# A change to a kernel

A Trainium2 kernel in raw Bass. Each change is traced through the code before it is run; then its result is given, and at the end why.

## The inputs

The reference program's inputs, by name, type and shape:

~~~text
x: float32 [2048, 512]
adj: float32 [2048, 2048]
L0_gnn_rel_pair_index: int32 [10000, 2]
L0_gnn_Wq: float32 [512, 512]
L0_gnn_bq: float32 [512]
L0_gnn_Wk: float32 [512, 512]
L0_gnn_bk: float32 [512]
L1_gnn_W_seq: float32 [512, 512]
L1_gnn_a1: float32 [32]
L1_gnn_a2: float32 [32]
L1_gnn_W_out: float32 [512, 512]
L1_gnn_b_out: float32 [512]
~~~

## The kernel

This version passes the check below. Parts that the changes do not touch are left out, as marked.

~~~python
from collections import namedtuple
from contextlib import ExitStack
import concourse.bass as bass
from concourse import mybir
F32 = mybir.dt.float32
BF16 = mybir.dt.bfloat16
I32 = mybir.dt.int32
U32 = mybir.dt.uint32
U8 = mybir.dt.uint8
U16 = mybir.dt.uint16
F8 = mybir.dt.float8e4
ALU = mybir.AluOpType
ACT = mybir.ActivationFunctionType
AX = mybir.AxisListType
P = 128
N = 2048
D = 512
NT = N // P
KT = D // P
EPS = 1e-5
NREL = 1500
ET = -(-NREL // P)
NE = ET * P
E = 10000
EP = 125
EC = E // EP
PLANES = 3
HA = 8
DK = D // HA
CH = NE // 512
BIG = float(2.0 ** 100)
DIAG = 1e-7
HB = 16
# ... lines 34 to 39 left out
NEAR = 2.0
SIGNS = 0x80808080
# ... lines 42 to 47 stand in the diff
    return k + ET if k < NU else k - NU
Programs = namedtuple("Programs", "sync gpsimd vector scalar tensor")
class FirstLayer:
    def __init__(self, nc, c, area_a, area_b, late, keep):
        sb = lambda name, shape, dt=F32: c.enter_context(nc.sbuf_tensor(f"f_{name}", shape, dt))
        sem = lambda name: c.enter_context(nc.semaphore(f"f_{name}"))
        self.qk = area_a[:, :].rearrange("p (w k j) -> p w k j", w=2, k=KT)
        self.rest = area_b[:, 0:NT * D].rearrange("p (t d) -> p t d", t=NT)
        self.tail = area_b[:, NT * D:].bitcast(BF16).rearrange("p (t d) -> p t d", t=NT)
        self.ex = area_b[:, :].rearrange("p (h j) -> p h j", h=HA)
        self.adjn = keep[:, :].bitcast(F8).rearrange("p (r j) -> p r j", r=ADJ_RING)
        words = NE // 4
# ... lines 60 to 72 stand in the diff
        self.chunk = [self.chunk0] + [region[:, at + D * i:at + D * (i + 1)].bitcast(F8).rearrange("p (j i) -> p j i", i=P)
                                      for i in range(2)]
        at += 2 * D
        self.xt = [region[:, at + D * i:at + D * (i + 1)] for i in range(3)]
# ... lines 77 to 86 stand in the diff
        self.nu, self.own, self.c0, self.c1 = (sb(name, [P, NU]) for name in ("nu", "own", "c0", "c1"))
        self.chunk0_ready = sem("chunk0")
        self.minus_big = sb("minus_big", [P, 1])
# ... lines 90 to 95 left out
        self.joined, self.cleared, self.marked, self.nbr_ready, self.low_ready, self.big_set = (
            sem("joined"), sem("cleared"), sem("marked"), sem("nbr"), sem("low"), sem("big_set"))
    def upper(self, words):
        return words.bitcast(BF16).rearrange("p (c w) -> p c w", w=2)[:, :, 1]
# ... lines 100 to 106 left out
        it = tile_at(k)
        pool.dma_start(self.adjn[:, k % ADJ_RING, :], io["adj"][it * P:(it + 1) * P, :]).then_inc(self.adj_in[k % ADJ_RING], 16)
    def scatter(self, pool, t, lo, hi):
        for e in range(lo, hi):
# ... lines 111 to 114 left out
            else:
                pool.wait_ge(self.plane_zero[plane], 16)
# ... lines 117 to 122 stand in the diff
    def join_planes(self, dve, r):
        rel = self.rel[r % 2]
        dve.wait_ge(self.rel_in[r % 2], 16 * PLANES * (r // 2 + 1))
        for i in range(1, PLANES):
            if i > 1:
                dve.wait_ge(self.joined, (PLANES - 1) * r + i - 1)
            dve.tensor_tensor(rel[:, 0, :].bitcast(U32), rel[:, 0, :].bitcast(U32), rel[:, i, :].bitcast(U32),
                              ALU.bitwise_or).then_inc(self.joined, 1)
    def mark_related(self, dve, r):
# ... lines 132 to 150 stand in the diff
    sem = lambda name: c.enter_context(nc.semaphore(name))
    wnat = f.wnat
# ... lines 153 to 164 stand in the diff
    x_in = [sem(f"s1_x_in{i}") for i in range(NT // CX)]
    w_in = [sem(f"s1_w_in{i}") for i in range(2)]
# ... lines 167 to 170 left out
    turned, copied, parted = sem("s1_turned"), sem("s1_copied"), f.parted
    bias_ready, proj, biased_out = sem("s1_b8"), f.proj, f.biased_out
    consts, consts_e, counted, own_ready, chain_u, adj_turned = (sem("s1_consts"), sem("s1_consts_e"), sem("s1_counted"),
                                                                 f.own_ready, sem("s1_chain"), sem("s1_adj_turned"))
    Q, K = 0, 1
    turns = ([("w", K, k) for k in range(KT)] + [("h", 0, i) for i in range(4)] + [("w", Q, k) for k in range(KT)]
# ... lines 177 to 296 left out
    def scalar(act):
        def norm(i):
# ... lines 299 to 302 left out
            for j in range(CX * i, CX * (i + 1)):
                act.activation(h[:, j, :], h[:, j, :], ACT.Relu, bias=nmr[:, j:j + 1],
                               scale=rstd[:, j:j + 1]).then_inc(h_ready, 1)
        def biased(lo, hi):
            for g in range(lo, hi):
                w, dt, ch = groups[g]
                act.wait_ge(proj, g + 1)
                act.activation(f.qk[:, w, dt, ch * 512:(ch + 1) * 512], ps[:, 4 + g % 4, :], ACT.Identity,
                               bias=bias8[:, dt:dt + 1] if w == Q else bias[:, 1, dt:dt + 1],
                               scale=DK ** -0.5 if w == Q else 1.0).then_inc(biased_out, 1)
# ... lines 313 to 331 left out
        for q in range(4):
            act.wait_ge(adj_turned, q + 1)
            act.activation(f.chunk0[:, 4 * q:4 * q + 4, :], ps[:, q, :].rearrange("p (j i) -> p j i", j=4), ACT.Copy,
                           scale=NEAR, saturate=False).then_inc(f.chunk0_ready, 1)
# ... lines 336 to 377 left out
def bank_rounds():
    def adj(*ks):
        return [("adj", k, q) for q in range(4) for k in ks if k < NT]
    def turns(n, *ms):
        return [("w", n - 1, m) for m in ms if 1 <= n <= ET]
    order = adj(1, NU) + adj(2, 3) + [("h", 0)] + adj(NU + 1) + [("proj", 0), ("one", -1), ("h", 1)] + adj(NU + 2)
# ... lines 384 to 393 stand in the diff
    sem = lambda name: c.enter_context(nc.semaphore(f"s2_{name}"))
    h = t["h"]
    Q, K = 0, 1
    qk, adjn, low, ex = f.qk, f.adjn, f.low, f.ex
    W, WT, chunk, xt, wseq, h2, h2T, sq = f.W, f.WT, f.chunk, f.xt, f.wseq, f.h2, f.h2T, f.sq
# ... lines 399 to 404 left out
    e1 = sb("e1", [P, 2, HA])
    z = sb("z", [P, HA])
    rz = sb("rz", [P, HA])
# ... lines 408 to 440 stand in the diff
        @block.sync
        def _(sp):
# ... lines 443 to 452 left out
            def store_chunk(k):
                sp.wait_ge(*((evicted, no["adj", k, 3] + 1) if k else (f.chunk0_ready, 4)))
                sp.dma_start(t["adj_chunks"][tile_at(k)], chunk[place(k)][:, :, :].rearrange("p j i -> p (j i)")
                             ).then_inc(chunk_out[place(k)], 16)
# ... lines 457 to 466 stand in the diff
            sp.dma_start(wseq[:, :, :], io["L1_gnn_W_seq"].rearrange("(t p) n -> p t n", p=P)).then_inc(wseq_in, 16)
            for i, a in enumerate((io["L1_gnn_a1"], io["L1_gnn_a2"])):
# ... lines 469 to 486 left out
            load_related(2)
# ... lines 488 to 493 stand in the diff
                if n + 4 < ET:
                    load_related(n + 4)
                if n + 1 < DIRECT:
                    store_seq(n + 1)
                if n + 5 < NT:
# ... lines 499 to 504 stand in the diff
                        sp.wait_ge(chunk_out[i], 16 * sum(place(k) == i for k in range(NT)))
                    for i in range(0, NT, 4):
                        sp.dma_start(t["adjT"][:, i:i + 4, :, :].rearrange("p t j i -> p t (j i)"),
# ... lines 508 to 515 stand in the diff
            for d, j in enumerate(DMA_FAR):
# ... lines 517 to 522 left out
        def _(pool):
            def load_adj(k):
                last = k - ADJ_RING
# ... lines 526 to 532 stand in the diff
            for e, k in LATE_LOADS.items():
                f.scatter(pool, t, done, e)
                if k == ADJ_RING:
# ... lines 536 to 540 left out
                done = e
            f.scatter(pool, t, done, EC)
# ... lines 543 to 549 stand in the diff
            count = [0]
            def begin_round(*key):
                assert no[key] == count[0], (key, count)
# ... lines 553 to 581 left out
            def gather(u, piece):
# ... lines 583 to 586 left out
                for i in range(6 * piece, 6 * piece + 6):
                    j, part = i // 3, i % 3
                    moving = (f.upper(h[:, j, :]), f.upper(f.rest[:, j, :]), f.tail[:, j, :])[part]
                    last = pe.matmul(ps[:, 7, :], chunk[place(u)][:, j, :], moving, start=(i == 0), stop=(i == 3 * NT - 1))
                if piece == 7:
                    last.then_inc(agg, 1)
            def gather_f32(m, blocks=(0, 1)):
                if m == 0:
# ... lines 595 to 603 stand in the diff
                                        W[r % 2][:, (2 * m + b) * P:(2 * m + b + 1) * P], t["ident"][:, :])
# ... lines 605 to 613 stand in the diff
                begin_round("one", n)
# ... lines 615 to 618 left out
                for k in range(KT):
# ... lines 620 to 632 stand in the diff
                if n == 0:
                    gather_f32(m, blocks)
                elif n <= ET:
                    aggregate(n - 1, m, blocks)
# ... lines 637 to 642 left out
            def project_part(k, lo, hi):
                turned = h2T if k < NT - 1 else last_hT
# ... lines 645 to 653 left out
            def turn_last_h():
# ... lines 655 to 666 stand in the diff
                pe.wait_ge(f.parted, 2 * NT)
# ... lines 668 to 689 left out
            def step(n):
                r, ka = n - 1, n + NU + 3
                turned, scored, chunked = 0 <= r < ET, n + 1 < ET, ka < NT
                if turned:
# ... lines 694 to 699 stand in the diff
                add_blocks(n, 0, (1,))
                if turned:
                    turn_w(r, 2)
# ... lines 703 to 717 left out
                if turned:
                    turn_w(r, 5)
                add_blocks(n, 4, (0,))
# ... lines 721 to 765 stand in the diff
                aggregate(r, 5)
                begin_round("proj", ET + 2)
# ... lines 768 to 782 left out
        def _(act):
            def copy_adj(k, q):
# ... lines 785 to 799 stand in the diff
                if 1 <= n < ET:
                    copy_w(n - 1, 1)
                act.wait_ge(written, no["one", n] + 1)
                act.activation(t["sc"][:, :, :, it], ps[:, 6, 2 * P:2 * P + 2 * HB].rearrange("p (i h) -> p i h", i=2),
                               ACT.Copy).then_inc(evicted, 1)
# ... lines 805 to 815 stand in the diff
            def relu(k):
# ... lines 817 to 819 left out
                act.activation(negmean[:, :], t["mv"][:, tile_at(k), 0:1], ACT.Copy, scale=-1.0).then_inc(negated, 1)
                act.wait_ge(negated, k + 1)
                if k:
                    act.wait_ge(written, no["h", k - 1] + 1)
                act.activation(h2[:, :], xt[k % 3][:, :], ACT.Relu, bias=negmean[:, 0:1]).then_inc(h2_ready, 1)
            def copy_h(k):
# ... lines 826 to 840 stand in the diff
                b = r % 2
                act.wait_ge(masked, HA * r + hd + 1)
                act.activation(ex[:, hd, 0:NREL], ex[:, hd, 0:NREL], ACT.Exp, bias=negm[:, b, hd:hd + 1], scale=-1.0,
                               accum_out=zs[:, b, hd:hd + 1]).then_inc(exped, 1)
# ... lines 845 to 882 left out
            def step(n):
                r, ka = n - 1, n + NU + 3
                turned, scored, chunked = 0 <= r < ET, n + 1 < ET, ka < NT
# ... lines 886 to 911 left out
                if scored:
                    exp(n + 1, 3)
                if turned:
# ... lines 915 to 931 stand in the diff
                    edges(n + 1)
                    exp(n + 1, 7)
            def last_steps():
                copy_w(ET - 2, 0).then_inc(evicted, 1)
# ... lines 936 to 965 stand in the diff
                heads.weights(act)
            front()
            for n in range(ET - 1):
                step(n)
# ... lines 970 to 982 stand in the diff
                                          a12[:, i, None, :].to_broadcast([P, HB, DH]), ALU.mult).then_inc(w12_prod, 1)
                        dve.wait_ge(w12_prod, m + 1)
                        dve.reduce_sum(w12[:, k, i * HB:(i + 1) * HB], prod, AX.X).then_inc(w12_ready, 1)
            def finish_unrelated(u):
                x = xt[u % 3]
                dve.wait_ge(agg, u + 1)
                dve.wait_ge(x_in[u % 3], 16 * (u // 3 + 1))
                dve.scalar_tensor_tensor(x[:, :], ps[:, 7, :], c0[:, u:u + 1], x[:, :], ALU.mult, ALU.add).then_inc(based, 1)
# ... lines 991 to 1000 stand in the diff
                if k:
                    dve.wait_ge(measured, 2 * k)
                dve.bn_stats(stats[:, :], xt[k % 3][:, :]).then_inc(measured, 1)
                dve.wait_ge(measured, 2 * k + 1)
                dve.bn_aggr(t["mv"][:, tile_at(k), :], stats[:, :]).then_inc(measured, 1)
            def clear(r):
# ... lines 1007 to 1016 stand in the diff
                                         ALU.add).then_inc(fac, 1)
                dve.wait_ge(fac, links + 1)
                dve.tensor_tensor(z[:, :], z[:, :], e1[:, b, :], ALU.add).then_inc(fac, 1)
# ... lines 1020 to 1023 left out
                dve.scalar_tensor_tensor(re[:, 0, :], rz[:, :], 1.0 / HA, e0[:, b, :], ALU.mult, ALU.mult,
                                         accum_out=cd[:, 0:1]).then_inc(fac, 1)
                dve.scalar_tensor_tensor(re[:, 1, :], rz[:, :], 1.0 / HA, e1[:, b, :], ALU.mult, ALU.mult,
# ... lines 1027 to 1034 stand in the diff
                dve.wait_ge(*((added, (HA - 1) * r + hd) if hd else (diag_added, r + 1)))
                dve.scalar_tensor_tensor(w, ex[:, hd, 0:NREL], r8[:, hd:hd + 1], w, ALU.mult, ALU.add
                                         ).then_inc(added if hd < HA - 1 else w_ready, 1)
            def mask(r, hd):
                dve.wait_ge(scores, HA * r + hd + 1)
                dve.wait_ge(f.low_ready, r + 1)
                if r:
# ... lines 1042 to 1053 stand in the diff
                finish_unrelated(1)
                measure(1)
# ... lines 1056 to 1068 left out
            def step(n):
# ... lines 1070 to 1081 left out
                    measure(n + 2)
                add_diagonal(n)
# ... lines 1084 to 1095 stand in the diff
            for i, j in enumerate(NEAR_TILES):
                dve.tensor_scalar(t["nadjT"][:, i, :].bitcast(U32).rearrange("p (t i) -> p t i", t=NT),
                                  t["adjT"][:, :, j, :].bitcast(U32), SIGNS, None, ALU.bitwise_xor).then_inc(t["lasting"], 1)
# ... lines 1099 to 1104 left out
            dve.wait_ge(measured, 2 * NT)
            dve.tensor_scalar(t["rstd"][:, 0, :], t["mv"][:, :, 1], EPS, None, ALU.add).then_inc(deviation, 1)
# ... lines 1107 to 1113 stand in the diff
    def __init__(self, nc, c, t, ps, keep):
        sem = lambda name: c.enter_context(nc.semaphore(f"s3_{name}"))
        self.t, self.ps = t, ps
        words = HB * NT
# ... lines 1118 to 1122 left out
        at = 8 * words + 2 * NT
# ... lines 1124 to 1127 left out
        self.scale = keep[:, at:at + 2 * NT].rearrange("p (k j) -> p k j", k=2)
        at += 2 * NT
        self.peak, self.warm, self.shift = (keep[:, at + i:at + i + 1] for i in range(3))
        self.consts, self.scored, self.scaled, self.topped, self.top_turned, self.peaked, self.top_all = (
            sem(n) for n in ("consts", "scored", "scaled", "topped", "top_turned", "peaked", "top_all"))
        self.chain, self.warmed, self.expd, self.sT_psum, self.sT_ready, self.rows_out = (
            sem(n) for n in ("chain", "warmed", "expd", "sT_psum", "sT", "rows_out"))
    def place(self, chunk, rows):
        flat = [c[:, :, :].rearrange("p j i -> p (j i)").bitcast(F32) for c in chunk]
        words = HB * NT
        self.sc = flat[1].rearrange("p (i h j) -> p i h j", i=2, h=HB)
        self.wexp = flat[2].rearrange("p (i h j) -> p i h j", i=2, h=HB)
        self.d, self.u = (flat[0][:, i * words:(i + 1) * words].rearrange("p (h j) -> p h j", h=HB) for i in range(2))
        self.s1T = rows[:, 0:2 * P].rearrange("p (g i) -> p g i", g=2)
        self.m = rows[:, 2 * P:2 * P + words].rearrange("p (h j) -> p h j", h=HB)
# ... lines 1143 to 1159 left out
    def vector(self, dve):
        t, ps, sc, d, u, m, wexp = self.t, self.ps, self.sc, self.d, self.u, self.m, self.wexp
        rstd = t["rstd"][:, 0, :]
# ... lines 1163 to 1199 left out
    def exps(self, act):
        act.wait_ge(self.chain, 1)
        for k, slope in ((0, 1.0), (1, SLOPE)):
            act.activation(self.t["e"][:, k, :, :].rearrange("p t h -> p h t"), self.d[:, :, :], ACT.Exp, bias=self.shift[:, 0:1],
                           scale=slope).then_inc(self.expd, 1)
# ... lines 1205 to 1209 left out
        ps, ident = self.ps, self.t["ident"]
# ... lines 1211 to 1226 left out
DMA_FAR = (0, 1, 3, 8, 9, 11, 12)
VECTOR_FAR = tuple(j for j in FAR if j not in POOL_FAR + DMA_FAR)
TURN = (2, 0, 4, 1, 5, 6, 3, 7, 10, 8, 9, 13, 14, 11, 15, 12)
# ... lines 1230 to 1232 left out
def stage4(nc, c, io, t, s, ps, output):
    sb = lambda name, shape, dt=F32: c.enter_context(nc.sbuf_tensor(f"s4_{name}", shape, dt))
    sem = lambda name: c.enter_context(nc.semaphore(f"s4_{name}"))
# ... lines 1236 to 1238 left out
    upper = tmp[:, :, :, :].bitcast(BF16).rearrange("p s j (c w) -> p s j c w", w=2)[:, :, :, :, 1]
# ... lines 1240 to 1246 left out
    value, rest, split, packed = sem("value"), sem("rest"), sem("split"), sem("packed")
# ... lines 1248 to 1251 left out
    summed, scaled, joined, inverse = sem("summed"), sem("scaled"), sem("joined"), sem("inverse")
# ... lines 1253 to 1479 left out
class Output:
    def __init__(self, nc, c, io, out, t, ps, area_h):
        sb = lambda name, shape, dt=F32: c.enter_context(nc.sbuf_tensor(name, shape, dt))
        sem = lambda name: c.enter_context(nc.semaphore(name))
        self.t, self.out, self.ps, self.area_h = t, out, ps, area_h
# ... lines 1485 to 1487 left out
        self.x_in = [sem(f"s5_x_in{i}") for i in range(4)]
        self.y_out, self.turned, self.turned_out, self.proj, self.biased, self.low, self.expd, self.added, self.done = (
            sem(f"s5_{n}") for n in ("y_out", "turned", "turned_out", "proj", "biased", "low", "expd", "added", "done"))
# ... lines 1491 to 1520 left out
        for it in range(1, NT):
# ... lines 1522 to 1547 left out
        for it in range(NT):
# ... lines 1549 to 1559 left out
        def exp(it):
            b = it % 2
            act.wait_ge(self.low, it + 1)
            act.activation(self.e[b][:, :], self.e[b][:, :], ACT.Exp).then_inc(self.expd, 1)
        copy(0)
        copy(1)
        for it in range(NT):
# ... lines 1567 to 1570 left out
        for it in range(NT):
# ... lines 1572 to 1574 left out
def build(nc, io, out, kind="Internal"):
# ... lines 1576 to 1581 left out
    with ExitStack() as c:
# ... lines 1583 to 1586 left out
        ps = c.enter_context(nc.psum_tensor("psum", [P, 8, 512], F32))
# ... lines 1588 to 1592 left out
        t["rstd"] = c.enter_context(nc.sbuf_tensor("rstd", [P, 2, NT], F32))
        t["mv"] = c.enter_context(nc.sbuf_tensor("mv", [P, NT, 2], F32))
        t["sc"] = c.enter_context(nc.sbuf_tensor("scores", [P, 2, HB, NT], F32))
        area_a, area_b = (c.enter_context(nc.sbuf_tensor(f"area_{n}", [P, 2 * KT * NE], F32)) for n in "ab")
        late = c.enter_context(nc.sbuf_tensor("late", [P, max((2 * PLANES + 5) * NE // 4, 2 * KT * D)], F32))
# ... lines 1598 to 1600 left out
        keep = c.enter_context(nc.sbuf_tensor("keep", [P, ADJ_RING * N // 4], F32))
# ... lines 1602 to 1637 left out
~~~

## The check

Each version is built for the chip and then run in the instruction-level simulator with its race detector on. The run must end, and the outputs must be finite and agree with the reference within bounds. A version can fail by a data race, a semaphore race, a deadlock, NaN or inf, wrong values, a read of memory that it has not written, or a refusal by the build. The simulator fills memory that was never written with NaN and refuses most reads of bytes that still belong to an earlier tile.

## Change 1, to the kernel above

~~~diff
--- before.py
+++ after.py
@@ -42,6 +42,7 @@
 ADJ_RING = 5
 REL = 0x38
 NU = NT - ET
+AG = ET // 2
 PLANE = (0,) + tuple(i % PLANES for i in range(EC - 1))
 LATE_LOADS = {60: ADJ_RING, 74: ADJ_RING + 1}
 def tile_at(k):
@@ -60,13 +61,13 @@
         self.rel = [late[:, i * PLANES * words:(i + 1) * PLANES * words].bitcast(U8).rearrange("p (i j) -> p i j", i=PLANES)
                     for i in range(2)]
         self.low = [late[:, (2 * PLANES + 2 * i) * words:(2 * PLANES + 2 * i + 2) * words].bitcast(BF16) for i in range(2)]
-        self.scored = late[:, (2 * PLANES + 4) * words:(2 * PLANES + 5) * words].bitcast(F8)
+        last = (2 * PLANES + 4) * words
         self.wnat = [late[:, i * KT * D:(i + 1) * KT * D].rearrange("p (k d) -> p k d", k=KT) for i in range(2)]
         self.chunk0 = sb("chunk0", [P, NT, P], F8)
         region = sb("region", [P, 20 * D])
         self.wT = [region[:, i * KT * D:(i + 1) * KT * D].rearrange("p (k d) -> p k d", k=KT) for i in range(2)]
         self.hT = region[:, 8 * D:20 * D].rearrange("p (k j) -> p k j", k=KT)
-        self.W = [region[:, i * N:(i + 1) * N] for i in range(2)]
+        self.W = [region[:, i * N:i * N + NE] for i in range(2)]
         at = 8 * D
         self.WT = [region[:, at + 2 * P * i:at + 2 * P * (i + 1)].rearrange("p (b i) -> p b i", b=2) for i in range(2)]
         at += 4 * P
@@ -77,10 +78,18 @@
         at += 3 * D
         self.wseq = region[:, at:at + KT * D].rearrange("p (k d) -> p k d", k=KT)
         at += KT * D
-        self.sq = [region[:, at + D * i:at + D * (i + 1)] for i in range(2)]
+        self.sq = region[:, at:at + D]
+        at += D
+        self.far_rest = [region[:, i * N + NE:(i + 1) * N].bitcast(BF16).rearrange("p (t d) -> p t d", t=2) for i in range(2)]
+        self.far_tails = region[:, at:at + D].bitcast(BF16).rearrange("p (t d) -> p t d", t=2)
+        self.far_tail = [self.far_tails[:, 0, :], self.far_tails[:, 1, :],
+                         late[:, last:last + D // 2].bitcast(BF16), sb("far_tail", [P, D], BF16)[:, :]]
+        far_chunk = [late[:, last + D // 2:last + D // 2 + P].bitcast(F8), sb("far_chunk", [P, 4 * P], F8)[:, :]]
+        self.far_chunk = [c.rearrange("p (j i) -> p j i", j=4) for c in far_chunk]
         self.h2 = sb("h2", [P, D])
         self.h2T = sb("h2T", [P, KT, P])
         self.zero = self.h2[:, 0:NE // 4].bitcast(I32)
+        self.begin_words = self.h2T[:, :, :].rearrange("p k i -> p (k i)")[:, 2 * EC:]
         self.pairs = self.h2T[:, :, :].rearrange("p k i -> p (k i)")[:, 0:2 * EC].bitcast(I32).rearrange("p (c s) -> p c s", s=2)
         self.parted, self.proj, self.biased_out, self.own_ready = sem("parted"), sem("proj"), sem("biased"), sem("own")
         self.negd, self.diag, self.eu = sb("negd", [P, 1]), sb("diag", [P, 1]), sb("eu", [P, 2])
@@ -117,6 +126,8 @@
             pool.indirect_dma_start(t["rel_planes"][plane].rearrange("i (j o) -> (i j) o", o=1),
                                     bass.IndirectOffsetOnAxis(ap=self.flat[0:EP, e:e + 1], axis=0),
                                     self.ones[0:EP, 0:1], None).then_inc(self.related[plane], 16)
+    def scored(self, r):
+        return self.rel[r % 2][:, 0, :].bitcast(F8)
     def clear_diagonal(self, dve, t, r):
         own = self.adjn[:, (r + NU) % ADJ_RING, r * P:(r + 1) * P].bitcast(U32)
         dve.tensor_tensor(own, own, t["offdiag8"][:, :].bitcast(U32), ALU.bitwise_and).then_inc(self.cleared, 1)
@@ -132,19 +143,17 @@
         near = self.adjn[:, (r + NU) % ADJ_RING, 0:NE].bitcast(U32)
         dve.wait_ge(self.joined, (PLANES - 1) * (r + 1))
         dve.wait_ge(self.cleared, r + 1)
-        if r:
-            dve.wait_ge(self.low_ready, r)
-        dve.tensor_tensor(self.scored.bitcast(U32), self.rel[r % 2][:, 0, :].bitcast(U32), near,
-                          ALU.bitwise_and).then_inc(self.marked, 1)
+        scored = self.scored(r).bitcast(U32)
+        dve.tensor_tensor(scored, scored, near, ALU.bitwise_and).then_inc(self.marked, 1)
         dve.wait_ge(self.marked, r + 1)
-        dve.tensor_tensor(near, near, self.scored.bitcast(U32), ALU.bitwise_xor).then_inc(self.nbr_ready, 1)
+        dve.tensor_tensor(near, near, scored, ALU.bitwise_xor).then_inc(self.nbr_ready, 1)
     def first_low(self, dve):
         dve.wait_ge(self.marked, 1)
-        dve.tensor_scalar(self.low[0][:, 0:NREL], self.scored[:, 0:NREL], BIG, -BIG, ALU.mult, ALU.add).then_inc(self.low_ready, 1)
+        dve.tensor_scalar(self.low[0][:, 0:NREL], self.scored(0)[:, 0:NREL], BIG, -BIG, ALU.mult, ALU.add).then_inc(self.low_ready, 1)
     def make_low(self, act, it):
         act.wait_ge(self.marked, it + 1)
         act.wait_ge(self.big_set, 1)
-        act.activation(self.low[it % 2][:, 0:NREL], self.scored[:, 0:NREL], ACT.Identity, bias=self.minus_big[:, 0:1],
+        act.activation(self.low[it % 2][:, 0:NREL], self.scored(it)[:, 0:NREL], ACT.Identity, bias=self.minus_big[:, 0:1],
                        scale=BIG).then_inc(self.low_ready, 1)
 def stage1(nc, c, io, t, s, ps, f):
     sb = lambda name, shape, dt=F32: c.enter_context(nc.sbuf_tensor(name, shape, dt))
@@ -153,12 +162,10 @@
     wT, hT, zero, rel = f.wT, f.hT, f.zero, f.pairs
     bias = sb("s1_bias", [P, 2, KT])
     bias8 = sb("s1_bias8", [P, KT])
-    stats = sb("s1_stats", [P, NT, 6])
-    mv = sb("s1_mv", [P, NT, 2])
-    std = sb("s1_std", [P, NT])
-    rstd = sb("s1_rstd", [P, NT])
-    nmr = sb("s1_nmr", [P, NT])
-    junk = sb("s1_junk", [P, P], BF16)
+    stats = f.begin_words[:, 0:6 * NT].rearrange("p (t s) -> p t s", t=NT)
+    mv = f.begin_words[:, 6 * NT:8 * NT].rearrange("p (t s) -> p t s", t=NT)
+    std, rstd, nmr = (f.begin_words[:, (8 + i) * NT:(9 + i) * NT] for i in range(3))
+    junk = f.begin_words[:, 11 * NT:11 * NT + P // 2].bitcast(BF16)
     nn, zu, rzu, cu, co = (sb(f"s1_{name}", [P, NU]) for name in ("nn", "zu", "rzu", "cu", "co"))
     h = t["h"]
     CX = 4
@@ -384,10 +391,10 @@
     for n in range(ET - 1):
         quarter = adj(n + NU + 3) or [None] * 4
         order += turns(n, 0) + [("proj", n + 1), ("one", n)] + turns(n, 2) + [quarter[0]] + turns(n, 3, 4) + [quarter[1]]
-        order += turns(n, 5) + [quarter[2]] + turns(n, 6) + [quarter[3]] + turns(n, 7) + [("h", n + 2)]
-    order += turns(ET - 1, 0) + [("proj", ET), ("one", ET - 1)] + turns(ET - 1, 2, 3, 4, 5, 6) + [("h", ET + 1)]
-    order += turns(ET - 1, 7) + [("proj", ET + 1), ("one", ET)] + turns(ET, 6, 7, 0, 1, 2, 3) + [("h", ET + 2)]
-    order += turns(ET, 4, 5) + [("one", ET + 1), ("proj", ET + 2), ("proj", ET + 3)]
+        order += turns(n, 5) + [quarter[2], quarter[3], ("h", n + 2)]
+    order += turns(ET - 1, 0) + [("proj", ET), ("one", ET - 1)] + turns(ET - 1, 2, 3, 4, 5) + [("h", ET + 1)]
+    order += [("proj", ET + 1), ("one", ET)] + turns(ET, 0, 1, 2, 3, 4) + [("h", ET + 2)]
+    order += turns(ET, 5) + [("one", ET + 1), ("proj", ET + 2), ("proj", ET + 3)]
     return {key: i for i, key in enumerate(key for key in order if key)}
 def stage2(nc, c, io, t, s, ps, f, heads, begin):
     sb = lambda name, shape, dt=F32: c.enter_context(nc.sbuf_tensor(f"s2_{name}", shape, dt))
@@ -408,33 +415,39 @@
     r8 = sb("r8", [P, HA])
     re = sb("re", [P, 2, HA])
     cd = sb("cd", [P, 2])
+    half = sb("half", [P, 2])
     stats = sb("stats", [P, 6])
     negmean = sb("negmean", [P, 1])
     c0, c1, diag = f.c0, f.c1, f.diag
     x_in = [sem(f"x_in{i}") for i in range(3)]
     y_out = [sem(f"y_out{i}") for i in range(3)]
     chunk_out = [sem(f"chunk_out{i}") for i in range(3)]
-    seq_out = [sem(f"seq_out{i}") for i in range(2)]
+    seq_out = sem("seq_out")
     wseq_in, a_in = sem("wseq_in"), sem("a_in")
     scores, masked, exped, rowsum, efac = sem("scores"), sem("masked"), sem("exped"), sem("rowsum"), sem("efac")
     fac, w_started, diag_added, added, w_ready = (sem("fac"), sem("w_started"), sem("diag_added"), sem("added"),
                                                   sem("w_ready"))
     written, evicted, agg, based, summed = sem("written"), sem("evicted"), sem("agg"), sem("based"), sem("summed")
+    far_in = sem("far_in")
+    far_summed = sem("far_summed")
     measured, negated, h2_ready = sem("measured"), sem("negated"), sem("h2")
     w12_prod, w12_ready, deviation = sem("w12_prod"), sem("w12"), sem("deviation")
-    last_turned, last_copied, last_scores, last_scored = (sem(f"last_{n}") for n in ("turned", "copied", "scores", "scored"))
+    last_psum, last_copied = sem("last_psum"), sem("last_copied")
     last_hT = W[0][:, 0:D].rearrange("p (k i) -> p k i", k=KT)
     PAIRS = HA // 2
     PLACE = {0: 0, 1: 1, 2: 0, 3: 2, NU: 2, NU + 1: 1, NU + 2: 2}
     ORDER = (0, 1, NU, 2, 3) + tuple(range(NU + 1, NT))
     GROUPS = 6 * KT
     DIRECT = NT - 3
+    LINKS = 6
     no = bank_rounds()
-    heads.place(chunk, sq[0])
+    heads.place(chunk, sq)
     def place(k):
         return PLACE[k] if k in PLACE else (k + 2) % 3
     def stored(k):
         return sum(place(x) == place(k) for x in ORDER[:ORDER.index(k)])
+    def far_bank(r):
+        return 7 if r < ET - 2 else r - ET + 3
     def turned_round(r, m):
         return no["one", r + 1] if m == 1 and r < ET - 1 else no["w", r, m]
     with nc.Block() as block:
@@ -457,10 +470,22 @@
             def store_seq(k):
                 it = tile_at(k)
                 sp.wait_ge(evicted, no["proj", k] + 1)
-                sp.dma_start(t["seq_rows"][it * P:(it + 1) * P, :], sq[k % 2][:, :]).then_inc(seq_out[k % 2], 16)
+                sp.dma_start(t["seq_rows"][it * P:(it + 1) * P, :], sq[:, :]).then_inc(seq_out, 16)
+            def load_far(i):
+                k = NU - 1 + i
+                sp.wait_ge(chunk_out[place(k)], 16 * (stored(k) + 1))
+                if i:
+                    sp.wait_ge(far_in, 16 * i)
+                if i >= 2:
+                    sp.wait_ge(far_summed, i - 1)
+                else:
+                    sp.wait_ge(f.proj, GROUPS)
+                sp.dma_start(f.far_chunk[i % 2], t["adj_chunks"][tile_at(k)][:, ET * P:].rearrange("p (j i) -> p j i", j=4)
+                             ).then_inc(far_in, 16)
             def load_related(r):
                 if r >= 2:
-                    sp.wait_ge(f.marked, r - 1)
+                    sp.wait_ge(f.low_ready, r - 1)
+                    sp.wait_ge(f.nbr_ready, r - 1)
                 f.load_related(sp, t, r)
             begin.sync(sp)
             sp.wait_ge(f.proj, GROUPS)
@@ -488,6 +513,8 @@
             store_seq(0)
             store_chunk(NU + 2)
             load_related(3)
+            load_far(0)
+            load_far(1)
             for n in range(NT - 2):
                 if n:
                     store_x(n + 2)
@@ -499,6 +526,8 @@
                     load_x(n + 5)
                 if n + NU + 3 < NT:
                     store_chunk(n + NU + 3)
+                if n + 2 <= ET:
+                    load_far(n + 2)
                 if n == ET - 2:
                     sp.wait_ge(scores, HA * ET)
                     for i in range(3):
@@ -508,8 +537,7 @@
                                      t["adj_chunks"][i:i + 4].rearrange("t p c -> p t c")).then_inc(t["adjT_in"], 16)
                 if n == ET - 1:
                     sp.wait_ge(w_ready, ET)
-                    for i in range(2):
-                        sp.wait_ge(seq_out[i], 16 * len(range(i, DIRECT, 2)))
+                    sp.wait_ge(seq_out, 16 * DIRECT)
                     for lo, hi in ((0, 3), (3, 6), (6, DIRECT - NU), (ET, NT)):
                         sp.dma_start(t["seq"][:, lo:hi, :], t["seq_rows"][lo * P:hi * P, :].rearrange("(t p) d -> p t d", p=P)
                                      ).then_inc(t["seq_in"], 16)
@@ -526,7 +554,7 @@
                 if last < NU:
                     pool.wait_ge(evicted, no["adj", last, 3] + 1)
                 else:
-                    pool.wait_ge(w_started, last - NU + 1)
+                    pool.wait_ge(w_started, 2 * (last - NU + 1))
                 f.load_adj(pool, io, k)
             begin.gpsimd(pool)
             done = 10 + 4 * ADJ_RING
@@ -543,7 +571,7 @@
             pool.wait_ge(f.rel_in[0], 16 * PLANES)
             for k in range(NU + 3, NT):
                 load_adj(k)
-            pool.wait_ge(w_started, ET)
+            pool.wait_ge(w_started, 2 * ET)
             heads.gpsimd(pool)
         @block.tensor
         def _(pe):
@@ -595,9 +623,30 @@
                     pe.wait_ge(based, NU - 1)
                 for b in blocks:
                     j = 2 * m + b
-                    last = pe.matmul(ps[:, 7, :], W[1][:, j * P:(j + 1) * P], h[:, j, :], start=(j == 0), stop=(j == NT - 1))
-                if m == HA - 1:
+                    if j == ET - 1:
+                        sum_far(0, 7, False)
+                    last = pe.matmul(ps[:, 7, :], W[1][:, j * P:(j + 1) * P], h[:, j, :], start=(j == 0), stop=(j == ET - 1))
+                if j == ET - 1:
                     last.then_inc(agg, 1)
+            def sum_far(i, bank, alone):
+                pe.wait_ge(far_in, 16 * (i + 1))
+                if i == 0:
+                    pe.wait_ge(f.parted, 2 * NT + 5)
+                for b in range(NT - ET):
+                    moving = (f.upper(h[:, ET + b, :]), f.far_rest[b // 2][:, b % 2, :], f.far_tail[b])
+                    for part in range(3):
+                        first, final = b == 0 and part == 0, b == NT - ET - 1 and part == 2
+                        last = pe.matmul(ps[:, bank, :], f.far_chunk[i % 2][:, b, :], moving[part],
+                                         start=alone and first, stop=alone and final)
+                last.then_inc(far_summed, 1)
+            def unrelated(r):
+                if r == 0:
+                    pe.wait_ge(based, NU)
+                elif r < ET - 2:
+                    pe.wait_ge(summed, NU + r)
+                else:
+                    pe.wait_ge(masked, HA * ET)
+                sum_far(r + 1, far_bank(r), True)
             def turn(r, m):
                 for b in range(2):
                     last = pe.transpose(ps[:, 6, b * P:(b + 1) * P],
@@ -605,9 +654,7 @@
                 return last
             def turn_w(r, m):
                 begin_round("w", r, m)
-                if r == ET - 1 and m == 6:
-                    pe.wait_ge(w_started, ET)
-                elif m == 0:
+                if m == 0:
                     pe.wait_ge(w_ready, r + 1)
                 turn(r, m).then_inc(written, 1)
             def turn_one_and_scores(n):
@@ -620,13 +667,14 @@
                     last = pe.matmul(ps[:, 6, 2 * P:2 * P + 2 * HB], h2T[:, k, :], w12[:, k, :], start=(k == 0), stop=(k == KT - 1))
                 last.then_inc(written, 1)
             def aggregate(r, m, blocks=(0, 1)):
-                order = tuple(range(HA)) if r < ET - 1 else (6, 7, 0, 1, 2, 3, 4, 5)
-                if m == order[0] and r < ET - 1:
-                    pe.wait_ge(*((summed, NU + r) if r else (based, NU)))
+                if m == 0 and blocks[0] == 0 and r < ET - 2:
+                    pe.wait_ge(based, NU + r + 1)
+                if m == 0 and blocks[0] == 0 and r == ET - 2:
+                    pe.wait_ge(summed, NU + r)
                 pe.wait_ge(evicted, turned_round(r, m) + 1)
                 for b in blocks:
                     last = pe.matmul(ps[:, 7 if r < ET - 1 else 0, :], WT[m % 2][:, b, :], h[:, 2 * m + b, :],
-                                     start=(m == order[0] and b == 0), stop=(m == order[-1] and b == 1))
+                                     start=(m == 0 and b == 0), stop=(m == AG - 1 and b == 1))
                 if blocks[-1] == 1:
                     last.then_inc(agg, 1)
             def add_blocks(n, m, blocks=(0, 1)):
@@ -655,12 +703,12 @@
                 pe.wait_ge(h2_ready, NT)
                 for b in range(KT):
                     last = pe.transpose(ps[:, 4, b * P:(b + 1) * P], h2[:, b * P:(b + 1) * P], t["ident"][:, :])
-                last.then_inc(last_turned, 1)
+                last.then_inc(last_psum, 1)
             def score_last():
                 pe.wait_ge(last_copied, 1)
                 for k in range(KT):
                     last = pe.matmul(ps[:, 5, 0:2 * HB], last_hT[:, k, :], w12[:, k, :], start=(k == 0), stop=(k == KT - 1))
-                last.then_inc(last_scores, 1)
+                last.then_inc(last_psum, 1)
             def front():
                 begin.tensor(pe)
                 pe.wait_ge(f.biased_out, GROUPS)
@@ -694,6 +742,8 @@
                     turn_w(r, 0)
                 if scored:
                     score(n + 1, 0)
+                if turned:
+                    unrelated(r)
                 project(n + 1)
                 add_blocks(n, 0, (0,))
                 turn_one_and_scores(n)
@@ -721,45 +771,37 @@
                 if chunked:
                     turn_adj(ka, 2)
                 add_blocks(n, 4, (1,))
-                if turned:
-                    turn_w(r, 6)
-                add_blocks(n, 5)
                 if chunked:
                     turn_adj(ka, 3)
                 if scored:
                     score(n + 1, 3)
-                if turned:
-                    turn_w(r, 7)
-                add_blocks(n, 6)
+                add_blocks(n, 5, (0,))
                 turn_h(n + 2)
-                add_blocks(n, 7)
+                add_blocks(n, 5, (1,))
             def last_steps():
                 r = ET - 2
                 turn_w(r, 0)
+                unrelated(r)
                 project(ET)
                 aggregate(r, 0)
                 turn_one_and_scores(ET - 1)
-                for m in range(2, 7):
+                for m in range(2, AG):
                     turn_w(r, m)
                     aggregate(r, m - 1)
                 turn_h(ET + 1)
-                aggregate(r, 6)
-                turn_w(r, 7)
+                aggregate(r, AG - 1)
+                unrelated(ET - 1)
                 project(ET + 1)
-                aggregate(r, 7)
                 turn_one_and_scores(ET)
                 r = ET - 1
-                turn_w(r, 6)
-                turn_w(r, 7)
-                aggregate(r, 6)
                 turn_w(r, 0)
-                aggregate(r, 7)
-                for m in range(1, 4):
+                for m in range(1, 5):
                     turn_w(r, m)
-                    aggregate(r, m - 1)
+                    aggregate(r, m - 1, (0,))
+                    if m < 4:
+                        aggregate(r, m - 1, (1,))
                 turn_h(ET + 2)
-                aggregate(r, 3)
-                turn_w(r, 4)
+                aggregate(r, 3, (1,))
                 turn_w(r, 5)
                 aggregate(r, 4)
                 turn_one_and_scores(ET + 1)
@@ -785,15 +827,14 @@
                 act.wait_ge(written, no["adj", k, q] + 1)
                 if q == 0 and stored(k):
                     act.wait_ge(chunk_out[place(k)], 16 * stored(k))
-                if k == NU - 1:
+                if k == NU - 1 and q < 3:
                     act.activation(W[1][:, 4 * q * P:4 * (q + 1) * P], ps[:, 6, :], ACT.Copy, scale=NEAR)
                 act.activation(chunk[place(k)][:, 4 * q:4 * q + 4, :], ps[:, 6, :].rearrange("p (j i) -> p j i", j=4),
                                ACT.Copy, scale=NEAR, saturate=False).then_inc(evicted, 1)
             def copy_w(r, m):
-                done = m if r < ET - 1 else (m + 2) % HA
                 act.wait_ge(written, turned_round(r, m) + 1)
                 if r or m >= 2:
-                    act.wait_ge(agg, NU + HA * r + done - 1)
+                    act.wait_ge(agg, NU + AG * r + m - 1)
                 return act.activation(WT[m % 2][:, :, :], ps[:, 6, 0:2 * P].rearrange("p (b i) -> p b i", b=2), ACT.Copy)
             def copy_one_and_scores(n):
                 it = tile_at(n + 1)
@@ -805,11 +846,11 @@
             def projected(k):
                 act.wait_ge(written, no["proj", k] + 1)
                 if k < DIRECT:
-                    if k >= 2:
-                        act.wait_ge(seq_out[k % 2], 16 * (k // 2))
+                    if k:
+                        act.wait_ge(seq_out, 16 * k)
                     else:
                         act.wait_ge(w12_ready, 2 * KT)
-                    act.activation(sq[k % 2][:, :], ps[:, 6, :], ACT.Copy).then_inc(evicted, 1)
+                    act.activation(sq[:, :], ps[:, 6, :], ACT.Copy).then_inc(evicted, 1)
                 else:
                     act.wait_ge(w_ready, ET)
                     act.activation(t["seq"][:, tile_at(k), :], ps[:, 6, :], ACT.Copy).then_inc(evicted, 1)
@@ -826,15 +867,20 @@
                 act.wait_ge(written, no["h", k] + 1)
                 act.activation(h2T[:, :, :], ps[:, 6, :].rearrange("p (k i) -> p k i", k=KT), ACT.Copy).then_inc(evicted, 1)
             def start_w(r):
-                act.wait_ge(fac, 6 * (r + 1))
+                act.wait_ge(fac, LINKS * (r + 1))
                 if r >= 2:
-                    act.wait_ge(written, no["w", r - 2, HA - 1] + 1)
-                act.activation(W[r % 2][:, :], adjn[:, (r + NU) % ADJ_RING, :], ACT.Copy, scale=cd[:, 0:1]).then_inc(w_started, 1)
+                    act.wait_ge(written, no["w", r - 2, AG - 1] + 1)
+                elif r == 1:
+                    act.wait_ge(agg, NU)
+                if r >= 2:
+                    act.wait_ge(based, NU + r - 1)
+                act.activation(half[:, r % 2:r % 2 + 1], cd[:, 0:1], ACT.Copy, scale=1.0 / NEAR).then_inc(w_started, 1)
+                act.activation(W[r % 2][:, :], adjn[:, (r + NU) % ADJ_RING, 0:NE], ACT.Copy, scale=cd[:, 0:1]).then_inc(w_started, 1)
             def count(r):
                 k = r + NU
                 act.wait_ge(f.nbr_ready, r + 1)
                 if r >= 2:
-                    act.wait_ge(fac, 6 * (r - 1))
+                    act.wait_ge(fac, LINKS * (r - 1))
                 act.activation(adjn[:, k % ADJ_RING, :], adjn[:, k % ADJ_RING, :], ACT.Copy, saturate=False,
                                accum_out=n0[:, r % 2:r % 2 + 1]).then_inc(rowsum, 1)
             def exp(r, hd):
@@ -915,17 +961,11 @@
                     copy_w(r, 5).then_inc(evicted, 1)
                 if chunked:
                     copy_adj(ka, 2)
-                if turned:
-                    copy_w(r, 6).then_inc(evicted, 1)
-                if scored:
-                    exp(n + 1, 4)
                 if chunked:
                     copy_adj(ka, 3)
                 if scored:
+                    exp(n + 1, 4)
                     exp(n + 1, 5)
-                if turned:
-                    copy_w(r, 7).then_inc(evicted, 1)
-                if scored:
                     exp(n + 1, 6)
                 copy_h(n + 2)
                 if scored:
@@ -936,30 +976,28 @@
                 start_w(ET - 1)
                 projected(ET)
                 copy_one_and_scores(ET - 1)
-                for m in range(2, 7):
+                for m in range(2, AG):
                     copy_w(ET - 2, m).then_inc(evicted, 1)
                 relu(ET + 1)
                 copy_h(ET + 1)
-                copy_w(ET - 2, 7).then_inc(evicted, 1)
                 projected(ET + 1)
                 copy_one_and_scores(ET)
-                for m in (6, 7, 0, 1, 2, 3):
+                for m in range(5):
                     copy_w(ET - 1, m).then_inc(evicted, 1)
                 relu(ET + 2)
                 copy_h(ET + 2)
-                for m in (4, 5):
-                    copy_w(ET - 1, m).then_inc(evicted, 1)
+                copy_w(ET - 1, 5).then_inc(evicted, 1)
                 copy_one_and_scores(ET + 1)
                 act.activation(t["rstd"][:, 1, 0:1], f.diag[:, 0:1], ACT.Sqrt)
                 relu(ET + 3)
                 act.wait_ge(deviation, 1)
                 act.activation(t["rstd"][:, 1, :], t["rstd"][:, 0, :], ACT.Sqrt).then_inc(deviation, 1)
-                act.wait_ge(last_turned, 1)
+                act.wait_ge(last_psum, 1)
                 act.activation(last_hT[:, :, :], ps[:, 4, :].rearrange("p (k i) -> p k i", k=KT), ACT.Copy).then_inc(last_copied, 1)
                 heads.warm_up(act)
-                act.wait_ge(last_scores, 1)
+                act.wait_ge(last_psum, 2)
                 act.activation(t["sc"][:, :, :, tile_at(ET + 3)], ps[:, 5, 0:2 * HB].rearrange("p (i h) -> p i h", i=2),
-                               ACT.Copy).then_inc(last_scored, 1)
+                               ACT.Copy).then_inc(last_copied, 1)
                 projected(ET + 2)
                 heads.exps(act)
                 projected(ET + 3)
@@ -970,13 +1008,22 @@
             last_steps()
         @block.vector
         def _(dve):
+            def keep_parts():
+                dve.wait_ge(f.proj, GROUPS)
+                dve.wait_ge(f.parted, 2 * NT)
+                for i in range(2):
+                    upper = f.rest[:, ET + 2 * i:ET + 2 * i + 2, :].bitcast(BF16).rearrange("p t (c w) -> p t c w", w=2)[:, :, :, 1]
+                    dve.tensor_copy(f.far_rest[i], upper).then_inc(f.parted, 1)
+                dve.tensor_copy(f.far_tails, f.tail[:, ET:ET + 2, :]).then_inc(f.parted, 1)
+                for b in (2, 3):
+                    dve.tensor_copy(f.far_tail[b], f.tail[:, ET + b, :]).then_inc(f.parted, 1)
             def score_weights():
                 dve.wait_ge(wseq_in, 16)
                 dve.wait_ge(a_in, 32)
                 for k in range(KT):
                     for i in range(2):
                         m = 2 * k + i
-                        prod = sq[i][:, :].rearrange("p (h d) -> p h d", h=HB)
+                        prod = (sq, W[0][:, 0:D])[i].rearrange("p (h d) -> p h d", h=HB)
                         if m >= 2:
                             dve.wait_ge(w12_ready, m - 1)
                         dve.tensor_tensor(prod, wseq[:, k, :].rearrange("p (h d) -> p h d", h=HB),
@@ -991,10 +1038,17 @@
                 dve.wait_ge(based, u + 1)
                 dve.scalar_tensor_tensor(x[:, :], h[:, tile_at(u), :], c1[:, u:u + 1], x[:, :], ALU.mult, ALU.add
                                          ).then_inc(summed, 1)
+            def finish_far(r):
+                k = r + NU
+                dve.wait_ge(far_summed, r + 2)
+                dve.wait_ge(w_started, 2 * (r + 1))
+                dve.wait_ge(x_in[k % 3], 16 * (k // 3 + 1))
+                dve.scalar_tensor_tensor(xt[k % 3][:, :], ps[:, far_bank(r), :], half[:, r % 2:r % 2 + 1], xt[k % 3][:, :],
+                                         ALU.mult, ALU.add).then_inc(based, 1)
             def finish(r):
                 k = r + NU
-                dve.wait_ge(agg, NU + HA * (r + 1))
-                dve.wait_ge(x_in[k % 3], 16 * (k // 3 + 1))
+                dve.wait_ge(agg, NU + AG * (r + 1))
+                dve.wait_ge(based, NU + r + 1)
                 dve.tensor_tensor(xt[k % 3][:, :], xt[k % 3][:, :], ps[:, 7 if r < ET - 1 else 0, :], ALU.add).then_inc(summed, 1)
             def measure(k):
                 dve.wait_ge(summed, k + 1)
@@ -1007,10 +1061,10 @@
                 dve.wait_ge(evicted, no["adj", r + NU, 3] + 1)
                 f.clear_diagonal(dve, t, r)
             def factors(r):
-                b, links = r % 2, 6 * r
+                b, links = r % 2, LINKS * r
                 dve.wait_ge(rowsum, r + 1)
                 if r:
-                    dve.wait_ge(w_started, r)
+                    dve.wait_ge(w_started, 2 * r)
                 dve.wait_ge(exped, HA * (r + 1))
                 dve.wait_ge(efac, 2 * (r + 1))
                 dve.scalar_tensor_tensor(z[:, :], e0[:, b, :], n0[:, b:b + 1], zs[:, b, :], ALU.mult,
@@ -1027,8 +1081,8 @@
                                          accum_out=cd[:, 1:2]).then_inc(fac, 1)
             def add_diagonal(r):
                 w = W[r % 2][:, r * P:(r + 1) * P]
-                dve.wait_ge(fac, 6 * (r + 1))
-                dve.wait_ge(w_started, r + 1)
+                dve.wait_ge(fac, LINKS * (r + 1))
+                dve.wait_ge(w_started, 2 * (r + 1))
                 dve.scalar_tensor_tensor(w, t["ident"][:, :], cd[:, 1:2], w, ALU.mult, ALU.add).then_inc(diag_added, 1)
             def add_head(r, hd):
                 w = W[r % 2][:, 0:NREL]
@@ -1042,12 +1096,14 @@
                     dve.wait_ge(*((added, (HA - 1) * (r - 1) + hd + 1) if hd < HA - 1 else (w_ready, r)))
                 elif hd == 0:
                     dve.wait_ge(agg, NU - 1)
+                    dve.wait_ge(f.parted, 2 * NT + 5)
                 dve.tensor_tensor_reduce(ex[:, hd, 0:NREL],
                                          ps[:, 3 * (hd % 2):3 * (hd % 2) + 3, :].rearrange("p c j -> p (c j)")[:, 0:NREL],
                                          low[r % 2][:, 0:NREL], -1.0, -DIAG, ALU.add, ALU.min,
                                          accum_out=negm[:, r % 2, hd:hd + 1]).then_inc(masked, 1)
             def front():
                 begin.vector(dve)
+                keep_parts()
                 finish_unrelated(0)
                 measure(0)
                 score_weights()
@@ -1084,12 +1140,15 @@
                 for p in range(PAIRS):
                     for hd in (2 * p, 2 * p + 1):
                         add_head(n, hd)
+                    if p == 0 and n:
+                        finish_far(n - 1)
                     for hd in (2 * p, 2 * p + 1):
                         if n + 1 < ET:
                             mask(n + 1, hd)
             front()
             for n in range(ET):
                 step(n)
+            finish_far(ET - 1)
             dve.wait_ge(t["adjT_in"], 64)
             dve.wait_ge(masked, HA * ET)
             dve.wait_ge(w_ready, ET)
@@ -1107,7 +1166,7 @@
             dve.wait_ge(deviation, 2)
             dve.reciprocal(t["rstd"][:, 0, :], t["rstd"][:, 1, :]).then_inc(deviation, 1)
             dve.wait_ge(deviation, 3)
-            dve.wait_ge(last_scored, 1)
+            dve.wait_ge(last_copied, 2)
             dve.wait_ge(t["seq_in"], 64)
             heads.vector(dve)
 class Heads:
~~~

### Trace

1. The hunks in order, with NT=16, ET=12, NU=4, AG=6, HA=8, D=512, NE=1536.
 - `AG`; `scored` buffer dropped; `W[i]` cut to NE words; `sq` becomes one buffer; new `far_rest`, `far_tails`, `far_tail`, `far_chunk`, `begin_words`.
 - `scored(r)` becomes plane 0 of `rel[r % 2]`; the `low_ready` wait of `mark_related` goes.
 - Stage 1 statistics and `junk` move into `h2T`.
 - `bank_rounds` loses the `w` rounds 6 and 7.
 - New `half`, `far_in`, `far_summed`, `far_bank`; `seq_out` becomes single; `last_*` semaphores are merged.
 - SP: `load_far`, new `load_related` waits, `store_seq`. Pool: doubled `w_started` counts.
 - PE: `sum_far`, `unrelated`, shorter `aggregate` and new round order.
 - ACT: `copy_adj`, `copy_w`, `projected`, `start_w`, `last_steps`.
 - DVE: `keep_parts`, `finish_far`, new `finish`, mask and factor waits.

2. Layout of `region` (10240 words). From 8D: WT 1D, chunks 2D, `xt` 3D, `wseq` 4D reach 18D; `sq` is 18D to 19D, `far_tails` 19D to 20D. It ends exactly. `far_rest[i]` is 512 words from `i*N+NE`, that is 2 x 512 bf16, disjoint from `W[i]`.
 In `late`, of size max(11*384, 4096)=4224: `last`=3840, `far_tail[2]` takes 3840 to 4096, `far_chunk[0]` takes 4096 to 4224. Exact again. `low[1]` ends at 3840. Closed.

3. Does `begin_words` fit? `h2T` has 512 words, `pairs` 160, so 352 remain; 11*16+64=240 are used. The first overwrite is `copy_h`, which waits `written` of a PE round in the later stage. Named SBUF changes by -960 bytes for the statistics and junk, and +1024+512+8; the total cannot be formed because several allocations are left out.

4. Are the kept parts written over live data? They alias `wT`, `hT` and `wnat[1]`. `keep_parts` waits `f.proj, GROUPS`: 24 groups are all projections, the last readers of `wT` and `hT` and later on PE than the last readers of `wnat[1]`. Its sources are ready by `f.parted, 2 * NT`, and five increments carry `parted` to 37. `ex` shares `area_b` with the sources; the first mask now waits `f.parted, 2 * NT + 5`. The first far matmul waits the same 37. The dropped `q=3` copy, into the old 2048-word W[1], lay on the words of `far_rest[1]`, and `q < 3` drops it. Closed.

5. Is the arithmetic equal? Chunk holds `NEAR` times the transposed adjacency; `half` is cd/NEAR, so the far part is cd times adjacency. `load_far(i)` takes tile 3+i, columns from 1536: 512 bytes as 4 x 128. `sum_far(r+1)` is therefore tile r+NU. Tile 3 uses W[1] with the same NEAR for 12 blocks, then `sum_far(0, 7, False)` inside the same accumulation group: start at j=0, stop at j=11 after the far matmuls. The three parts repeat those of `gather`. Equal.

6. `far_in` and the ring. Each load waits `far_in, 16 * i`, so one is in flight and no partial count can mix. Reuse waits `far_summed, i - 1`, meaning `sum_far(i-2)` is done. Source order: tile 3 has place 2 and `stored`=1, wait 32; tile 4 has place 2 and `stored`=0, wait 16; tile 5 has place 1 and `stored`=1, wait 32. Could tile 6's store fill the count of 32? Its eviction first waits `chunk_out[2]` at 32. No.

7. Can SP and PE lock? At SP n, `load_far(n+2)` waits `far_summed` n+1, that is `sum_far(n)`, issued in PE step n. PE step n needs `load_far(n)`, from SP n-2 or the front. n=0: `sum_far(0)` sits in `add_blocks(0, 5, (1,))` and needs the front's load. n=5: `load_far(7)` waits `sum_far(5)`. n=10: `load_far(12)` waits `far_summed` 11, from `unrelated(9)` in step 10; `unrelated(11)` comes in `last_steps`. No cycle.

8. Bank 7. For r=0 `unrelated` waits `based` 4, so `finish_unrelated(3)` has read the bank. For r=5 it waits `summed` 9, that is `finish(4)`. Then `far_summed` releases `finish_far`, which raises `based` to NU+r+1, and `aggregate(r, 0)` waits exactly that before its start. For r=10 and 11 the far sums go to banks 1 and 2 after `masked` 96, when the score banks 0 to 5 have been read; `aggregate(10)` waits `summed` 14 on bank 7, and r=11 uses bank 0. The Trainium skill makes two engines in one bank and quadrant an error; these waits keep them apart. Closed.

9. DVE against PE. DVE step n runs `measure(n+2)` before `add_diagonal(n)`; tile n+2 is r=n-2, so `finish(n-2)` must precede it, supplying the `summed` count for `unrelated(n-1)`. `finish_far(n-1)` then needs `far_summed` n+1, which PE issues after `score(n+1, 0)`; the masks that free its banks belong to DVE step n-1. After step 11, `finish_far(11)` needs `far_summed` 13; PE first does `turn_h(13)`, whose tile is measured in DVE step 11. It proceeds.

10. `half` and `w_started`. Two increments per r; consumers wait 2(r+1), `factors(r)` 2r, Pool 2(last-NU+1). Rewriting `half[r % 2]` waits `based, NU + r - 1`, which is `finish_far(r-2)`; r=11 gives 14, after `finish_far(9)`. W[1] at r=1 waits `agg, NU`, after the f32 gather. Later r wait round `("w", r-2, 5)`. Closed.

11. WT counts. `agg` gains 6 per r. `copy_w(r, 0)` waits NU+6r-1, the end of (r-1, 4), the last reader of WT[0]; m=1 waits NU+6r, the end of (r-1, 5); m=5 waits (r, 3). The PE tail, w11 rounds 0 to 4, h 14, w11 round 5, one 13, equals `bank_rounds` and the ACT tail. The split block (3,1) is issued after `turn_h(14)`, and `copy_w(11, 5)` waits for it. Closed.

12. Single `sq`. `projected(k)` waits `seq_out` 16k, that is `store_seq(k-1)` at SP k-2. Before it SP runs `load_related(k+2)`, now waiting `low_ready` k+1, i.e. `make_low(k)`. Does ACT issue `make_low(k)` before `projected(k)`? ACT's calls of `make_low` are left out. SP n's former wait on `mark_related(n+2)` indicates that marks run two rows ahead, which leaves room; the printed lines show no cycle, but this stays the least settled wait. `prod` in W[0] lies behind `w12_ready`, and `projected(0)` waits all 8.

13. `scored` in place: a reload of `rel[r % 2]` waits `low_ready` and `nbr_ready` at r-1, both readers of row r-2. With the old wait gone, can `make_low(1)` count before `first_low`? `make_low(1)` needs `marked` 2. The call order of `first_low` and `mark_related(1)` is left out; if it is the natural one, both come from DVE, whose queue the Trainium skill calls strict FIFO, so the count stays ordered.

14. Merged tail semaphores: `last_psum` 1 then 2, with `score_last` behind `last_copied` 1; DVE waits `last_copied` 2. The chain is linear.

15. No printed line yields a fault. The riskiest new access is the far sum into bank 7, closed by `pe.wait_ge(based, NU + r + 1)` and `pe.wait_ge(summed, NU + r)`. The residual doubts are a hang through the tighter `seq_out` and `low_ready` waits, then a space refusal. The forecast is a pass.

Verdict before the run: it passes the check (chance of passing: 77 in 100).

### Result

The version passed the check. It also gave the right result on a Trainium2 chip.

## Why change 1 passed

A near version failed with a data race:

~~~text
RaceCondition: Single-core race (core 0)
WRITE(late) without proper synchronization with prior op READ(late) which is DVE instruction #181, but this WRITE is only synchronized with DVE instructions through #180. The current op is SDMA packets on HWDGE queue of SP (qSPDynamicHW) engines 0,1,2,3,4,5,6,7,8,9,10,11,12,13,14,15 (#43 on engine 0).
Prior Instruction I-4078 : DVE TensorTensor wait:S[f_marked]>=3 out=[dt.uint32@keep_set+512:[[2560, 128], [1, 384]]] in=[dt.uint32@keep_set+512:[[2560, 128], [1, 384]], dt.uint32@late_set:[[4224, 128], [1, 384]]] op=AluOpType.bitwise_xor  update:S[f_nbr]++1
[cut]
~~~

From that version to this one (the hunks that bear on the fault; 15 others are left out):

~~~diff
--- before.py
+++ after.py
@@ -480,8 +482,9 @@
                     sp.wait_ge(f.proj, GROUPS)
                 sp.dma_start(f.far_chunk[i % 2], t["adj_chunks"][tile_at(k)][:, ET * P:].rearrange("p (j i) -> p j i", j=4)
-                             ).then_inc(far_in[i % 2], 16)
+                             ).then_inc(far_in, 16)
             def load_related(r):
                 if r >= 2:
                     sp.wait_ge(f.low_ready, r - 1)
+                    sp.wait_ge(f.nbr_ready, r - 1)
                 f.load_related(sp, t, r)
             begin.sync(sp)
~~~

The place that broke in the near version is the row mask. The kernel before the change wrote it to a separate `self.scored`, so `rel[r % 2]` was free once `marked` counted. Now `scored(r)` is plane 0 of `rel[r % 2]`, and two later instructions read it: `make_low` on ACT (for row 0 `first_low` on DVE), and the DVE `bitwise_xor` that increments `nbr_ready`. From row 2 on, both wait for `marked` r+1 and neither waits for the other, directly or through other work, so the count of one does not cover the other. `load_related(r)` refills the same bytes by DMA two rows later and must wait for both readers of row r-2.

The passing version has `sp.wait_ge(f.low_ready, r - 1)` and `sp.wait_ge(f.nbr_ready, r - 1)`. The near version lacked the second.

Its message names DVE #181, an xor with `wait:S[f_marked]>=3`, so row 2. It reads `late_set` from offset 0, which is `rel[0]`, and works on `keep_set+512`, which is ring slot (2+4)%5=1. The SP write is therefore likely `load_related(4)`. Its `low_ready` 3 implies `marked` 3, which is DVE #180 or earlier, but not the xor.

The rule, every reader of a buffer before its refill, comes from the code and the message. The near version on a chip: not run.

The trace in hindsight. Step 13 decided it: "a reload of `rel[r % 2]` waits `low_ready` and `nbr_ready` at r-1, both readers of row r-2". The trace gave this a clause and named bank 7 as the riskiest access, though the near failure lay here. The recounted layout (10240 and 4224 words), `far_in`, `far_summed`, `based` (14 at r=11) and `agg` counts all agree with the code.

Steps 12 and 13 rested on left-out lines: where ACT calls `make_low`, and the order of `first_low` against `mark_related(1)`. Step 4 also leaned on left-out stage 1 code for the last readers of `wnat[1]`. The result settles, for this build and run, the doubts about a hang through `seq_out` and `low_ready` and about space.

To carry over. When a result is moved in place into a buffer that a DMA refills, list every later reader of it on each engine and check that the refill waits for counts that together cover the completion of each; a count that one reader raises does not by itself cover another, on another engine, that merely starts from the same semaphore.
